# A change to a kernel

A Trainium2 kernel in raw Bass. Each change is traced through the code before it is run; then its result is given, and at the end why.

## The inputs

From the reference program:

~~~python
kernel_name = 'mk_metaformer_d4_conv_nhwc256_r4_afb31f'
~~~

The reference program's inputs, by name, type and shape:

~~~text
x: float32 [16, 16, 16, 64]
L0_conv_w1: float32 [64]
L0_conv_b1: float32 [1]
L0_conv_w2: float32 [64]
L0_conv_b2: float32 [1]
L0_conv_w3: float32 [64]
L0_conv_b3: float32 [1]
L0_ffn_attention_mask: float32 [8, 1, 1, 1024]
L0_ffn_wr: float32 [64, 1]
L0_ffn_br: float32 [1]
L0_ffn_w1: float32 [64, 256]
L0_ffn_b1: float32 [256]
L0_ffn_w2: float32 [256, 64]
L0_ffn_b2: float32 [64]
L1_conv_om_kernel: float32 [3, 3, 64, 27]
L1_conv_om_bias: float32 [27]
L1_conv_kernel: float32 [576, 64]
L1_conv_bias: float32 [64]
L1_ffn_gate_w: float32 [64, 8]
L1_ffn_gate_b: float32 [8]
L1_ffn_W1: float32 [8, 64, 128]
L1_ffn_b1: float32 [8, 128]
L1_ffn_W2: float32 [8, 128, 64]
L1_ffn_b2: float32 [8, 64]
L2_conv_W: float32 [64, 64]
L2_ffn_router_w: float32 [8, 64]
L2_ffn_w1: float32 [8, 64, 64]
L2_ffn_b1: float32 [8, 64]
L2_ffn_w2: float32 [8, 64, 64]
L2_ffn_b2: float32 [8, 64]
L3_conv_w: float32 [64, 64, 3, 3]
L3_conv_b: float32 [64]
L3_conv_u1: complex64 [64, 1, 1, 1]
L3_conv_u2: complex64 [1, 64, 1, 1]
L3_conv_u3: complex64 [1, 1, 3, 1]
L3_ffn_Wr: float32 [64, 8]
L3_ffn_br: float32 [8]
L3_ffn_ln_g: float32 [8, 64]
L3_ffn_ln_b: float32 [8, 64]
L3_ffn_W1: float32 [8, 64, 256]
L3_ffn_b1: float32 [8, 256]
L3_ffn_W2: float32 [8, 256, 64]
L3_ffn_b2: float32 [8, 64]
~~~

## The kernel

This version passes the check below. Parts that the changes do not touch are left out, as marked.

~~~python
from contextlib import ExitStack
import concourse.bass as bass
from concourse import mybir
F32 = mybir.dt.float32
F32R = mybir.dt.float32r
BF16 = mybir.dt.bfloat16
I32 = mybir.dt.int32
ALU = mybir.AluOpType
ACT = mybir.ActivationFunctionType
AX = mybir.AxisListType
P = 128
C = 64
IMG = 16
NT = 4
BLK = NT * P
PIX = IMG * IMG
E = 8
NB = 8
TAPS = 9
KEEP = PIX // 2 - 1
# ... lines 21 to 32 left out
def metaformer(nc, a, out):
    ctx = ExitStack()
    with ctx:
        def sb(name, shape, dt=F32):
            return ctx.enter_context(nc.sbuf_tensor(name, shape, dt))
        def sem(name):
            return ctx.enter_context(nc.semaphore(name))
        banks = ctx.enter_context(nc.psum_tensor("banks", [P, 8, 512], F32))
        bank = [banks[:, i, :] for i in range(8)]
        X = sb("X", [P, NB * NT, C])
        V = [sb(f"V{u}", [P, NT, C]) for u in range(2)]
        XN = sb("XN", [P, NT, C])
        VT = [sb(f"VT{u}", [C, BLK]) for u in range(2)]
# ... lines 46 to 57 left out
        yt = sb("yt", [P, PIX])
# ... lines 59 to 62 left out
        ident = sb("ident", [P, P])
        identb = sb("identb", [P, P], BF16)
        ones = sb("ones", [P, PIX])
# ... lines 66 to 68 left out
        before = sb("before", [P, 2, PIX])
# ... lines 70 to 87 left out
        Ex = view(scratch, 4 * BLK, (NT, PIX))
# ... lines 89 to 93 left out
        junk = sb("junk", [P, PIX])
# ... lines 95 to 103 left out
        tmp = sb("tmp", [P, NT, C])
# ... lines 105 to 121 left out
        S = view(scratch, 0, (3, 2, BLK))
# ... lines 123 to 131 left out
        b2 = {3: sb("b2_3", [E, C]), 5: sb("b2_5", [E, C]), 7: sb("b2_7", [E, C])}
        wgrow = sb("wgrow", [E, C])
        lng = sb("lng", [E, 2, C])
        lngT = sb("lngT", [P, 2, E])
        hid = view(scratch, 0, (4, BLK))
        lg = sb("lg", [P, NT, E])
        ex = sb("ex", [P, NT, E])
        mx = sb("mx", [P, NT])
        sc = sb("sc", [P, NT, E])
        oh1 = sb("oh1", [P, NT, E])
        oh2 = sb("oh2", [P, NT, E])
        l2 = sb("l2", [P, NT, E])
        zz = sb("zz", [P, NT])
        cw = [sb(f"cw{u}", [P, NT, E]) for u in range(2)]
# ... lines 146 to 152 stand in the diff
        sim = [view(region, 2 * BLK * (2 + u), (2, BLK)) for u in range(2)]
        tval = [sb(f"tval{u}", [P, NT, C]) for u in range(2)]
        Ko = sb("Ko", [C, C, TAPS])
        Ki = sb("Ki", [C, TAPS, C])
        Ki_hi = sb("Ki_hi", [P, TAPS, C], F32R)
        Ki_lo = sb("Ki_lo", [P, TAPS, C], F32R)
        c6b = sb("c6b", [P, C])
        ct = sb("ct", [C, BLK])
        ubc = sb("ubc", [P, 3, 2])
        va = sb("va", [C, 2])
        vb = sb("vb", [C, 2])
        vc = sb("vc", [P, 2, 3])
        dc = sb("dc", [P, 2, 2, 3])
# ... lines 166 to 196 left out
        v_turned = sem("v_turned")
        vt_ready = sem("vt_ready")
# ... lines 199 to 234 left out
        hat_made = sem("hat_made")
        hb_ready = sem("hb_ready")
        hb_done = sem("hb_done")
        z_psum = sem("z_psum")
        z_copied = sem("z_copied")
        ht_psum = sem("ht_psum")
        ht_ready = sem("ht_ready")
        xr_psum = sem("xr_psum")
        xr_ready = sem("xr_ready")
        yr_psum = sem("yr_psum")
        s_ready = sem("s_ready")
        s_used = sem("s_used")
        e_psum = sem("e_psum")
# ... lines 248 to 253 stand in the diff
        ch_act = sem("ch_act")
        sig_ready = sem("sig_ready")
        stored = sem("stored")
        x_v = a["x"].rearrange("b h w c -> (b h w) c").rearrange("(t p) c -> p t c", p=P)
        out_v = out.rearrange("b h w c -> (b h w) c").rearrange("(t p) c -> p t c", p=P)
        def row(ap):
            return ap.rearrange("(o n) -> o n", o=1)
        def col(ap):
            return ap.rearrange("(n o) -> n o", o=1)
        def bcast(ap, n):
            return row(ap).to_broadcast([n, ap.shape[0]])
        first_loads = [
            (gbias[:, 0:1], bcast(a["L0_conv_b1"], P)), (gbias[:, 1:2], bcast(a["L0_conv_b2"], P)),
            (gbias[:, 2:3], bcast(a["L0_conv_b3"], P)), (gbias[:, 3:4], bcast(a["L0_ffn_br"], P)),
            (Ko[:], a["L3_conv_w"].rearrange("o i h w -> o i (h w)")),
            (va[:], a["u1"]), (vb[:], a["u2"]),
            (ubc[:].rearrange("p h r -> p (h r)"), bcast(a["u3"].rearrange("h r -> (h r)"), P)),
        ]
        loads = [
            (W2b[:], a["L0_ffn_w2"].rearrange("(n p) c -> p n c", p=P)),
            (b1b[:], a["L0_ffn_b1"].rearrange("(n p) -> p n", p=P)), (b2b[:], row(a["L0_ffn_b2"])),
            (omb[:], col(a["L1_conv_om_bias"])),
# ... lines 276 to 282 stand in the diff
            (b2[5][:], a["L2_ffn_b2"]),
            (c6b[:], bcast(a["L3_conv_b"], P)),
            (Wg[7][:], a["L3_ffn_Wr"]), (bg[7][:], bcast(a["L3_ffn_br"], P)),
            (lng[:, 0, :], a["L3_ffn_ln_g"]), (lng[:, 1, :], a["L3_ffn_ln_b"]),
            (W2[7][:].rearrange("h (e j) c -> h e j c", j=2), a["L3_ffn_W2"].rearrange("e (j h) c -> h e j c", j=2)),
            (b1[7][:].rearrange("h (e j) -> h e j", j=2), a["L3_ffn_b1"].rearrange("e (j h) -> h e j", j=2)),
            (b2[7][:], a["L3_ffn_b2"]),
            (W2[5][0:C, :, 0:C], a["L2_ffn_w2"].rearrange("(n v) h c -> v h n c", v=2)[0]),
            (W2[5][C:P, :, C:2 * C], a["L2_ffn_w2"].rearrange("(n v) h c -> v h n c", v=2)[1]),
        ]
        for rows in (slice(0, C), slice(C, P)):
            first_loads += [
                (gcol[rows, 0:1], col(a["L0_conv_w1"])), (gcol[rows, 1:2], col(a["L0_conv_w2"])),
                (gcol[rows, 2:3], col(a["L0_conv_w3"])), (gcol[rows, 3:4], a["L0_ffn_wr"]),
            ]
            loads += [
# ... lines 299 to 304 stand in the diff
                (W1[5][rows].rearrange("c n (v h) -> c (n v) h", v=2), a["L2_ffn_w1"].rearrange("e c h -> c e h")),
                (W1[7][rows].rearrange("c (e j) h -> c e (j h)", j=2), a["L3_ffn_W1"].rearrange("e c h -> c e h")),
            ]
        def trips(eng, s, body):
            with eng.Fori(0, NB // 2 - 1) as i:
                body(i, s, s, 0)
            body(NB // 2 - 1, s, s + 1, NB)
        ctx.enter_context(nc.allow_non_contiguous_dma(reason="small vectors onto partitions"))
        block = ctx.enter_context(nc.Block())
        OFFS_PAIR = 0
        TAP_PAIR = (1, 1, 0, 0, 1, 1, 0, 0, 1)
        LAST_PAIR = (1, 0, 1, 0, 1, 0, 1, 0, 1)
        Z_PAIR = (1, 0, 1, 0)
        def pair(p):
# ... lines 319 to 322 left out
        def _(sp):
            for b in range(2):
                sp.dma_start(X[:, NT * b:NT * b + NT, :], x_v[:, NT * b:NT * b + NT, :]).then_inc(first_loaded, 16)
            for dst, src in first_loads:
                sp.dma_start(dst, src).then_inc(first_loaded, 16)
            for b in range(2, NB):
                sp.dma_start(X[:, NT * b:NT * b + NT, :], x_v[:, NT * b:NT * b + NT, :]).then_inc(x_loaded, 16)
# ... lines 330 to 332 left out
            with sp.Fori(0, NB) as b:
                sp.wait_ge(block_done, b + (7 * NB + 1 + CREDIT))
                sp.dma_start(out_v[:, bass.ds(b * NT, NT), :], X[:, bass.ds(b * NT, NT), :]).then_inc(stored, 16)
            sp.wait_ge(stored, 16 * NB)
        @block.gpsimd
        def _(pool):
            steps = [0]
            def link(ins):
                steps[0] += 1
                ins.then_inc(pool_step, 1)
                pool.wait_ge(pool_step, steps[0])
# ... lines 344 to 351 left out
            pool.memset(ident[:], 0.0)
            link(pool.memset(spread[:], 0.0))
            link(pool.affine_select(out=ident[:], in_=ident[:], compare_op=ALU.not_equal, fill=1.0, base=0,
                                    pattern=[[-1, P]], channel_multiplier=1))
            link(pool.tensor_copy(identb[:], ident[:]))
            pool.memset(before[:], 1.0).then_inc(consts_ready, 1)
            pool.wait_ge(consts_ready, 1)
            link(pool.affine_select(out=before[:], in_=before[:], compare_op=ALU.is_gt, fill=0.0, base=0,
                                    pattern=[[P, 2], [-1, PIX]], channel_multiplier=1))
# ... lines 361 to 385 left out
            def mul(out, x, y):
                link(pool.tensor_tensor(out, x, y, ALU.mult))
# ... lines 388 to 391 left out
            def over(v, n, axis):
                w = v.rearrange("p (o h w) -> p o h w", o=1, h=1) if axis == 0 else v.rearrange("p (o h w) -> p o h w", o=1, w=1)
                return w.to_broadcast([P, n, 3, 3])
            mhw = Mm[:].rearrange("p r (h w) -> p r h w", h=3)
            cp4 = cp[:].rearrange("p a r (h w) -> p a r h w", h=3)
            def products(v, axis):
                for r2 in range(2):
                    ins = pool.tensor_tensor(cp4[:, :, r2], mhw, over(v[:, r2], 2, axis), ALU.mult)
# ... lines 400 to 405 left out
            def front():
# ... lines 407 to 411 left out
                for r2 in range(2):
                    d2 = dc[:, 0].rearrange("p r (h w) -> p r h w", h=1).to_broadcast([P, 2, 3, 3])
                    ins = pool.tensor_tensor(cp4[:, r2], d2, over(dc[:, 1, r2], 2, 1), ALU.mult)
# ... lines 415 to 425 left out
            def times_q(t):
                for r2 in range(2):
                    ins = pool.tensor_tensor(cp[0:C, r2], t[:, r2:r2 + 1, :].to_broadcast([C, 2, TAPS]), qv[0:C], ALU.mult)
# ... lines 429 to 450 left out
            def inverse(j, norm, scale):
                if scale is None:
                    link(pool.tensor_scalar(factor(11), norm, 1e-12, None, ALU.add))
                else:
                    link(pool.tensor_scalar(factor(11), norm, scale, 1e-12, ALU.mult, ALU.add))
                link(pool.tensor_tensor(factor(j), factor(11), minus1[:], ALU.pow))
            def seg3(n):
# ... lines 458 to 471 left out
                pool.tensor_scalar(Mm[:].rearrange("p r k -> p (r k)"), msum[:, 0:2 * TAPS], factor(10), None, ALU.mult)
                pool.tensor_scalar(vc[:, 0], dc[:, 1, 0], factor(3), None, ALU.mult)
                pool.tensor_scalar(vc[:, 1], dc[:, 1, 1], factor(3), -1.0, ALU.mult, ALU.mult)
                link(pool.tensor_scalar(va[:], au[:], scl[0:C, 9:10], None, ALU.mult))
# ... lines 476 to 480 left out
            link(pool.tensor_scalar(vb[:, 1:2], vb[:, 1:2], -1.0, None, ALU.mult))
# ... lines 482 to 486 left out
            def sigma():
# ... lines 488 to 492 left out
                pool.tensor_tensor(invsig[:], factor(0), factor(1), ALU.mult).then_inc(sig_ready, 1)
            def prep(b, s):
# ... lines 495 to 505 left out
            def body(i, s, s_next, wrap):
                for u in range(2):
# ... lines 508 to 514 left out
                    if u == 0:
                        prep(i * 2 + 2 - wrap, s_next)
                    elif not wrap:
                        prep(i * 2 + 3, s)
# ... lines 519 to 530 left out
            prep(0, 0)
            for s in range(8):
                prep(1, s)
# ... lines 534 to 537 left out
                    powers(MOE0[s])
                if s == 6:
                    sigma()
                trips(pool, s, body)
        @block.scalar
        def _(act):
            def copy_turned(dst, ready):
                for h in range(2):
                    ins = act.activation(dst.rearrange("c (m h n) -> c m h n", m=2, h=2)[:, :, h, :],
                                         bank[6][h * C:(h + 1) * C, 0:2 * P].rearrange("c (m n) -> c m n", m=2), ACT.Copy)
                ins.then_inc(ready, 1)
            def pad(b, s, u):
                act.wait_ge(vt_ready, b + (NB * s + 1))
                act.activation(VP[u][:, :, 1:IMG + 1, 1:IMG + 1],
# ... lines 552 to 558 stand in the diff
                if s in SPLIT0:
                    copy_turned(VS[u][0:C], hi_ready)
                if s in PADDED and padded:
                    pad(b, s, u)
            def slot1(n):
                act.wait_ge(ch_pe, n * 3 + 3)
                act.activation(T1[:], bank[6][0:C, 256:256 + 2 * TAPS].rearrange("p (k r) -> p r k", r=2),
                               ACT.Copy).then_inc(ch_act, 1)
            def slot2(n):
                act.wait_ge(ch_pe, n * 3 + 4)
                v = bank[6][0:C, 256:256 + 2 * TAPS].rearrange("p (k r) -> p r k", r=2)
                act.activation(U[:, 0, :], v[:, 1, :], ACT.Copy, scale=-1.0)
                act.activation(U[:, 1:3, :], v, ACT.Copy).then_inc(ch_act, 1)
            def slot3(n):
                act.wait_ge(ch_pe, n * 3 + 5)
                act.activation(msum[:], bank[6][:, 280:280 + 2 * TAPS + 4], ACT.Copy).then_inc(ch_act, 1)
            def prep_ahead(i, u, s, s_next, wrap):
                if u == 0 and s_next < 8:
                    prep(i * 2 + 2 - wrap, s_next, 0)
                elif u == 1 and not wrap:
                    prep(i * 2 + 3, s, 1)
            def gate_stage(i, s, s_next, wrap):
                for u in range(2):
                    b = i * 2 + u
                    act.wait_ge(a_bias, b + 1)
                    for t in range(NT):
                        ins = act.activation(Ex[:, t, :], bank[2 * u][:, (t // 2) * PIX:(t // 2 + 1) * PIX], ACT.Exp,
# ... lines 586 to 593 left out
                    prep_ahead(i, u, s, s_next, wrap)
# ... lines 595 to 601 left out
            def topk_stage(i, s, s_next, wrap):
                for u in range(2):
# ... lines 604 to 608 left out
                    prep_ahead(i, u, s, s_next, wrap)
# ... lines 610 to 612 left out
            def hats_start(b):
                act.wait_ge(om_ready, b + 1)
                om = pair(OFFS_PAIR)[:, 1, 0:P].rearrange("p (t f) -> p t f", t=NT)
                act.activation(offs[:], om[:, :, 0:2 * TAPS], ACT.Copy)
# ... lines 617 to 623 left out
            def hats_part(g, v, q):
                act.wait_ge(hat_ready, g + (q + 1))
                act.activation(HB[v][:].rearrange("p n (a r) -> p a n r", a=2)[:, :, :, IMG * q:IMG * q + IMG],
                               (hats if q == 0 else rest)[:], ACT.Copy).then_inc(hb_ready, 1)
            def z_out(g, v, t):
                act.wait_ge(z_psum, g + 1)
                act.activation(Z[v][:, t, :].rearrange("p (h n) -> p h n", h=2),
                               pair(Z_PAIR[t])[:, :, 0:TAPS * C // 2], ACT.Copy).then_inc(z_copied, 1)
            def ht_out(g, slot, taps):
                act.wait_ge(ht_psum, g + 1)
                act.activation(HT[:, slot, 0:taps, :].rearrange("r k n -> r (k n)"),
                               bank[7][0:HAT, 0:taps * BLK // 2].bitcast(BF16), ACT.Copy).then_inc(ht_ready, 1)
            def xr_out(n, k):
                act.wait_ge(xr_psum, n + 1)
                act.wait_ge(s_ready, n + 1)
                act.activation(XR[:, k % 3, :], bank[0][:, :], ACT.Copy).then_inc(xr_ready, 1)
            def deform_start(s):
# ... lines 641 to 645 left out
                prep(1, s, 1)
# ... lines 647 to 655 left out
            def deform_stage(i, s, s_next, wrap):
                for u in range(2):
# ... lines 658 to 678 left out
                    if u == 0:
                        prep(i * 2 + 2 - wrap, s_next, 0, padded=False)
                    elif not wrap:
                        prep(i * 2 + 3, s, 1, padded=False)
# ... lines 683 to 703 left out
            def expert_stage(i, s, s_next, wrap):
                per = MOE[s]
                for u in range(2):
                    m = i * 2 + (MOE0[s] + u)
                    for c in range(per):
# ... lines 709 to 711 left out
                        if c == 1:
                            act.wait_ge(cw_turned, m + 1)
                            act.activation(cwT[:], bank[6][0:E, :], ACT.Copy).then_inc(cwt_ready, 1)
                        if s in STEP0 and u == 0 and c == per - 2:
                            slot2(i + STEP0[s])
                    prep_ahead(i, u, s, s_next, wrap)
            def similarities(m, u):
                for j in range(2):
                    act.wait_ge(e_psum, m + (j + 1))
                    act.activation(relu[u][:, j, :], bank[2 * u + j][:, :], ACT.Relu).then_inc(relu_ready, 1)
                act.wait_ge(relu_ready, m + 2)
                act.activation(sim[u].rearrange("p m n -> p (m n)"), relu[u].rearrange("p m n -> p (m n)"),
                               ACT.Square).then_inc(sim_ready, 1)
            def attention_stage(i, s, s_next, wrap):
# ... lines 726 to 731 stand in the diff
                    prep_ahead(i, u, s, s_next, wrap)
            act.preload_act_table(ACT.Exp)
            slot2(-1)
            act.wait_ge(ch_pe, 2)
            act.activation(msum[:, 0:2 * TAPS], bank[6][:, 280:280 + 2 * TAPS], ACT.Copy).then_inc(ch_act, 1)
            prep(0, 0, 0)
            prep(1, 0, 1)
            trips(act, 0, gate_stage)
            act.preload_act_table(ACT.Gelu_apprx_tanh)
            prep(1, 1, 1)
            trips(act, 1, topk_stage)
            act.preload_act_table(ACT.Exp)
            deform_start(2)
            trips(act, 2, deform_stage)
            act.preload_act_table(ACT.Gelu)
            for s, stage in enumerate((expert_stage, attention_stage, expert_stage, conv_stage, expert_stage), 3):
                prep(1, s, 1)
# ... lines 749 to 752 left out
        def _(pe):
# ... lines 754 to 758 left out
            for k in range(TAPS):
                ins = pe.transpose(bank[k // 8][0:C, (k % 8) * C:(k % 8 + 1) * C], Ko[:, :, k], ident[0:C, 0:C])
            ins.then_inc(set_pe, 1)
            def later_weights():
                pe.wait_ge(w_loaded, 16 * len(loads))
                pe.transpose(bank[2][0:C, 0:E], wgrow[:], ident[0:E, 0:E])
                for j in range(2):
                    ins = pe.transpose(bank[2][0:C, E * (j + 1):E * (j + 2)], lng[:, j, :], ident[0:E, 0:E])
# ... lines 767 to 777 left out
            def contract(vec):
                m = bank[6][:, 280:280 + 2 * TAPS]
                pe.matmul(m, vec[:, 0:1].to_broadcast([C, P]), U[:, 0:2, :].rearrange("p r k -> p (r k)"),
                          start=True, stop=False)
                pe.matmul(m, vec[:, 1:2].to_broadcast([C, P]), U[:, 1:3, :].rearrange("p r k -> p (r k)"),
# ... lines 783 to 803 left out
            def turn_v(b, s, u):
                if s or not isinstance(b, int) or b:
                    pe.wait_ge(vt_ready, b + NB * s)
# ... lines 807 to 809 left out
                for m in range(2):
                    ins = pe.transpose(bank[6][:, m * P:(m + 1) * P], V[u][:, 2 * m:2 * m + 2, :].rearrange("p t c -> p (t c)"),
                                       ident[:])
                ins.then_inc(v_turned, 1)
            def turn_xn(b, s, u):
                if s == 7:
                    pe.wait_ge(xn_ready, b + 1)
                    pe.wait_ge(vt_ready, b + (NB * s + 1))
                    for m in range(2):
                        ins = pe.transpose(bank[6][:, m * P:(m + 1) * P], XN[:, 2 * m:2 * m + 2, :].rearrange("p t c -> p (t c)"),
                                           ident[:])
                    ins.then_inc(xn_turned, 1)
            def prep(b, s, u):
                turn_v(b, s, u)
                turn_xn(b, s, u)
            def prep_ahead(part, i, u, s, s_next, wrap):
                if u == 0 and s_next < 8:
                    part(i * 2 + 2 - wrap, s_next, 0)
                elif u == 1 and not wrap:
                    part(i * 2 + 3, s, 1)
# ... lines 830 to 840 left out
            def gate_start(s):
                pe.wait_ge(vt_ready, 1)
                gate_rows(0, 0)
                prep(1, s, 1)
            def gate_stage(i, s, s_next, wrap):
                for u in range(2):
                    b = i * 2 + u
                    pe.wait_ge(vt_ready, b + 2)
# ... lines 849 to 855 left out
                    prep_ahead(prep, i, u, s, s_next, wrap)
            def topk_stage(i, s, s_next, wrap):
                for u in range(2):
                    b = i * 2 + u
                    pe.wait_ge(vt_ready, b + (NB * s + 1))
# ... lines 861 to 865 left out
                    pe.wait_ge(vt_ready, b + (NB * s + 2))
# ... lines 867 to 877 left out
                    prep_ahead(prep, i, u, s, s_next, wrap)
            def window(u, m, k):
                return VP[u][:, m, k // 3:k // 3 + IMG, k % 3:k % 3 + IMG]
            def offsets(v):
                om = pair(OFFS_PAIR)[0:3 * TAPS, 0, :]
                for k in range(TAPS):
                    pe.matmul(om, OMK_hi[:, k, :], window(v, slice(0, 2), k), start=(k == 0), stop=False)
                    ins = pe.matmul(om, OMK_lo[:, k, :], window(v, slice(0, 2), k), start=False, stop=(k == TAPS - 1))
                ins.then_inc(omt_psum, 1)
            def turn_offsets():
                for t in range(NT):
                    ins = pe.transpose(pair(OFFS_PAIR)[:, 1, 32 * t:32 * t + 3 * TAPS], omt[:, t * P:(t + 1) * P],
                                       ident[0:3 * TAPS, 0:3 * TAPS])
                ins.then_inc(om_ready, 1)
            def turn_output(dst):
                for h in range(2):
                    ins = pe.transpose(dst.rearrange("p (m h c) -> p h m c", m=2, h=2)[:, h], yt[:, h * P:(h + 1) * P], ident[:])
# ... lines 895 to 913 left out
            def gather(n, k, v):
                pe.wait_ge(s_ready, n + 1 + 3)
                for h in range(2):
                    for m in range(2):
                        ins = pe.matmul(bank[1][m * C:(m + 1) * C, 0:PIX], Z[v][:, 2 * m + h, k * C:(k + 1) * C],
                                        S[:, k % 3, h, m * PIX:(m + 1) * PIX], start=(k == 0 and h == 0),
                                        stop=(k == TAPS - 1 and h == 1), skip_group_check=True)
                ins.then_inc(s_used, 1)
            def deform_start(s):
# ... lines 923 to 929 left out
                prep(1, s, 1)
# ... lines 931 to 947 left out
            def deform_stage(i, s, s_next, wrap):
                for u in range(2):
# ... lines 950 to 1004 left out
                    if u == 0:
                        prep(i * 2 + 2 - wrap, s_next, 0)
                    elif not wrap:
                        prep(i * 2 + 3, s, 1)
# ... lines 1009 to 1015 left out
                    pe.wait_ge(vt_ready, b + (NB * s + 3) if more else NB * s + NB + 1)
# ... lines 1017 to 1044 left out
                    turn_output(bank[1][:, PIX:2 * PIX])
                    if not wrap:
                        turn_offsets()
            def logits(m, s, u):
                for t in range(NT):
                    v = VT[u][:, t * P:(t + 1) * P] if s == 7 else tokens(u, t)
                    ins = pe.matmul(bank[7][:, E * t:E * (t + 1)], v, Wg[s][:], start=True, stop=True)
                ins.then_inc(logits_ready, 1)
            def expert_start(s):
                logits(MOE0[s], s, 0)
                prep(1, s, 1)
            def expert_stage(i, s, s_next, wrap):
                per = MOE[s]
                for u in range(2):
# ... lines 1059 to 1061 left out
                    if more:
                        pe.wait_ge(vt_ready, b + (NB * s + 2))
# ... lines 1064 to 1072 left out
                    def second(c):
# ... lines 1074 to 1076 left out
                        for t in range(NT):
                            if c == 0:
                                pe.wait_ge(y_used, i * (2 * NT) + (NT * (MOE0[s] + u) + t + 1))
                            tok = slice(t * P, (t + 1) * P)
# ... lines 1081 to 1090 left out
                    for c in range(per):
                        if c + 1 < per:
                            first(c + 1)
                        if c == 0:
                            pe.wait_ge(cw_ready, m + 1)
                            pe.wait_ge(xt_ready if s == 7 else vt_ready, b + (2 if s == 7 else NB * s + 2) if more
# ... lines 1097 to 1101 left out
                            for t in range(NT):
                                ins = pe.transpose(bank[6][0:E, t * P:(t + 1) * P], cw[u][:, t, :], ident[:])
                            ins.then_inc(cw_turned, 1)
                        if c or s not in STEP0:
                            second(c)
                        if c == BIAS_AT[s]:
                            pe.wait_ge(cwt_ready, m + 1)
                            pe.wait_ge(lg_ready, m + (2 if more else 1))
                            for t in range(NT):
                                ins = pe.matmul(bank[7][:, 256 + t * C:256 + (t + 1) * C], cwT[:, t * P:(t + 1) * P], b2[s][:],
                                                start=True, stop=True)
                            ins.then_inc(b2_ready, 1)
                        if s in STEP0 and u == 0 and c == per - 3:
                            pe.wait_ge(cwt_ready, m + 1)
                            slot2(i + STEP0[s])
                        if s in STEP0 and u == 0 and c == per - 2:
                            pe.wait_ge(ch_act, i * 3 + (3 * STEP0[s] + 4))
                        if c == per - 2:
# ... lines 1120 to 1135 stand in the diff
            def attention_stage(i, s, s_next, wrap):
                for u in range(2):
                    b = i * 2 + u
                    if u == 0 or not wrap:
                        pe.wait_ge(vt_ready, b + (NB * s + 2))
                        pe.wait_ge(tval_ready, b + 1)
                        pe.wait_ge(relu_ready, i * 4 + (2 * u + 2))
                        attention_products(1 - u)
# ... lines 1144 to 1157 stand in the diff
                    pe.wait_ge(vp_ready, b + (NB + 1))
                    pe.wait_ge(block_done, b + (NB * s + 1))
                    for k in range(TAPS):
                        for j, kernel in enumerate((Ki_hi, Ki_lo)):
                            ins = pe.matmul(bank[4 + u][0:C, :], kernel[:, k, :], window(u, slice(0, 2), k),
                                            start=(k == 0 and j == 0), stop=(k == TAPS - 1 and j == 1))
                    ins.then_inc(y_ready, 1)
                    prep_ahead(prep, i, u, s, s_next, wrap)
                    pe.wait_ge(yt_ready, b + (NB + 1))
                    pe.matmul(bank[2 + u][:, PIX:PIX + 1], ones[0:C, 0:P], ones[0:C, 0:1], start=True, stop=True)
                    for t in range(NT):
                        ins = pe.transpose(bank[2 + u][:, t * C:(t + 1) * C], ct[:, t * P:(t + 1) * P], ident[0:C, 0:C])
                    ins.then_inc(y_turned, 1)
            prep(0, 0, 0)
            for s, stage in enumerate((gate_stage, topk_stage, deform_stage, expert_stage, attention_stage,
# ... lines 1173 to 1183 left out
                else:
                    if s == 1:
                        later_weights()
                    prep(1, s, 1)
                trips(pe, s, stage)
        @block.vector
        def _(vec):
# ... lines 1191 to 1196 left out
            def link(ins):
                mark(ins)
                settle()
# ... lines 1200 to 1211 left out
            for j, k in enumerate((0, 2, 3)):
                w = gcol[:, k:k + 1].to_broadcast([P, P])
# ... lines 1214 to 1226 left out
            def later_weights():
# ... lines 1228 to 1230 left out
                for rows in (slice(0, C), slice(C, P)):
                    mark(vec.tensor_copy(Ki_hi[rows], Ki[:]))
# ... lines 1233 to 1237 left out
                for rows in (slice(0, C), slice(C, P)):
                    mark(vec.tensor_tensor(Ki_lo[rows], Ki[:], Ki_hi[0:C].bitcast(F32), ALU.subtract))
# ... lines 1240 to 1242 left out
                for rows in (slice(0, C), slice(C, P)):
                    mark(vec.tensor_copy(Wg[5][rows], bank[2][0:C, 0:E]))
                    mark(vec.tensor_copy(lngT[rows], bank[2][0:C, E:3 * E].rearrange("c (j e) -> c j e", j=2)))
# ... lines 1246 to 1249 left out
                for e in range(E):
                    w = W1[7][:, 2 * e:2 * e + 2, :]
                    mark(vec.tensor_scalar(w, w, lngT[:, 0, e:e + 1], None, ALU.mult))
# ... lines 1253 to 1257 left out
            def stats_of(src, eps, ready):
                for t in range(NT):
                    mark(vec.bn_stats(stats[:, t, :], src(t)))
                settle()
                for t in range(NT):
                    mark(vec.bn_aggr(moments[:, t, :], stats[:, t, :]))
                settle()
                vec.tensor_scalar(vareps[:], moments[:, :, 1], eps, None, ALU.add).then_inc(ready, 1)
            def prep_stats(b, s):
                if s == 0 and not isinstance(b, int):
                    vec.wait_ge(x_loaded, 16 * (NB - 2))
                stats_of(lambda t: X[:, bass.ds(b * NT + t, 1), :].rearrange("p o c -> p (o c)"), EPS_OF[s], var_ready)
            def prep_norm(b, s, u):
# ... lines 1271 to 1277 stand in the diff
                    vec.wait_ge(v_ready, b + (NB * s + 1))
                    stats_of(lambda t: V[u][:, t, :], EPS_T, var2_ready)
                    vec.wait_ge(rstd2_ready, b + 1)
                    if not isinstance(b, int) or b:
                        vec.wait_ge(xn_turned, b)
                    for t in range(NT):
                        ins = vec.tensor_scalar(XN[:, t, :], V[u][:, t, :], moments[:, t, 0:1], rstd[:, t:t + 1],
                                                ALU.subtract, ALU.mult)
                    ins.then_inc(xn_ready, 1)
            def prep_split(b, s, u):
                if s in SPLIT0:
                    vec.wait_ge(hi_ready, b + (SPLIT0[s] + 1))
                    for h in range(2):
# ... lines 1291 to 1293 left out
                    ins.then_inc(xt_ready if s == 7 else vt_ready, 1)
# ... lines 1295 to 1305 left out
            def xblock(b):
                return X[:, bass.ds(b * NT, NT), :]
            def gate_stage(i, s, s_next, wrap):
                for u in range(2):
                    b = i * 2 + u
                    rows = bank[2 * u][:, :].rearrange("p (m n) -> p m n", m=2)
                    vec.wait_ge(a_rows, b + 1)
                    mark(vec.tensor_reduce(rowmax[:], rows, AX.X, ALU.max))
                    mark(vec.tensor_reduce(rowmin[:], rows, AX.X, ALU.min))
# ... lines 1315 to 1318 left out
                    mark(vec.tensor_scalar(xb1[:], x1[:], gbias[:, 0:1], None, ALU.mult))
                    settle()
                    for m in range(2):
                        mark(vec.tensor_scalar(phi[:, 2 * m:2 * m + 2], x1[:, 2 * m:2 * m + 2], hi1[:, m:m + 1], None, ALU.mult))
                        mark(vec.tensor_scalar(plo[:, 2 * m:2 * m + 2], x1[:, 2 * m:2 * m + 2], lo1[:, m:m + 1], None, ALU.mult))
# ... lines 1324 to 1328 left out
                    for t in range(NT):
                        m = t // 2
                        mark(vec.scalar_tensor_tensor(junk[:], bank[2 * u + 1][:, m * PIX:(m + 1) * PIX], gbias[:, 2:3],
                                                      Ex[:, t, :], ALU.add, ALU.mult, accum_out=num[:, t:t + 1]))
                        settle()
                    link(vec.reciprocal(den[:], den[:]))
                    vec.tensor_tensor(feats[:], num[:], den[:], ALU.mult).then_inc(a_feat, 1)
# ... lines 1336 to 1338 left out
                    for t in range(NT):
                        xt = X[:, bass.ds(b * NT + t, 1), :].rearrange("p o c -> p (o c)")
                        ins = vec.scalar_tensor_tensor(xt, V[u][:, t, :], gate[:, t:t + 1], xt, ALU.mult, ALU.add)
# ... lines 1342 to 1346 left out
            def topk_stage(i, s, s_next, wrap):
                for u in range(2):
# ... lines 1349 to 1351 left out
                    for t in range(NT):
                        mark(vec.scalar_tensor_tensor(Ex[:, t, 0:P], wrow[:, t * P:(t + 1) * P], 1.0, ident[:],
                                                      ALU.mult, ALU.mult, accum_out=wcol[:, t:t + 1]))
                    ahead(prep_stats, i, u, s, s_next, wrap)
                    settle()
                    for t in range(NT):
                        w = wrow[:, (t // 2) * PIX:(t // 2 + 1) * PIX]
                        mark(vec.scalar_tensor_tensor(Ex[:, t, :], w, wcol[:, t:t + 1], ones[:], ALU.is_gt, ALU.mult,
                                                      accum_out=above[:, t:t + 1]))
                    settle()
                    for t in range(NT):
                        w = wrow[:, (t // 2) * PIX:(t // 2 + 1) * PIX]
                        mark(vec.scalar_tensor_tensor(Ex[:, t, :], w, wcol[:, t:t + 1], before[:, t % 2, :], ALU.is_equal,
                                                      ALU.mult, accum_out=tied[:, t:t + 1]))
                    settle()
                    link(vec.tensor_tensor(above[:], above[:], tied[:], ALU.add))
                    mark(vec.scalar_tensor_tensor(coef[:], above[:], float(KEEP), wcol[:], ALU.is_lt, ALU.mult))
                    link(vec.tensor_tensor(XV[:], xblock(b), V[u][:], ALU.add))
# ... lines 1370 to 1372 left out
                    link(vec.tensor_tensor(tmp[:], bank[4 + u][:, 0:NT * C].rearrange("p (t c) -> p t c", t=NT),
                                           coef[:].rearrange("p (t o) -> p t o", o=1).to_broadcast([P, NT, C]), ALU.mult))
                    vec.tensor_tensor(xblock(b), XV[:], tmp[:], ALU.add).then_inc(block_done, 1)
# ... lines 1376 to 1378 left out
            def hats_distances(b):
                vec.wait_ge(emask_ready, b + 1)
                h5 = hats[:].rearrange("p a (m t k) g -> p a m t k g", m=2, t=2)
                for j in range(2):
                    for m in range(2):
                        off = offs[:, 2 * m:2 * m + 2, j:2 * TAPS:2].rearrange("p t (k o) -> p t k o", o=1)
                        mark(vec.tensor_tensor(h5[:, j, m], grid[:, j], off.to_broadcast([P, 2, TAPS, IMG]), ALU.add))
                settle()
                vec.nop().then_inc(dist_ready, 1)
                link(vec.tensor_scalar(mask[:], emask[:], 1.0, 0.5, ALU.add, ALU.mult))
                mark(vec.reciprocal(mask[:], mask[:]))
            def hats_masked(b):
                vec.wait_ge(hat_made, b + 1)
                settle()
                link(vec.tensor_tensor(hats[:, 0], hats[:, 0],
                                       mask[:].rearrange("p t (k o) -> p (t k) o", o=1).to_broadcast([P, NT * TAPS, IMG]),
                                       ALU.mult))
# ... lines 1396 to 1409 left out
            def products(n, k, p):
# ... lines 1411 to 1413 left out
                xr = XR[:, k % 3, :].rearrange("p (o n) -> p o n", o=1).to_broadcast([P, 2, BLK])
                vec.tensor_tensor(S[:, k % 3], pair(p), xr, ALU.mult).then_inc(s_ready, 1)
# ... lines 1416 to 1425 left out
            def deform_stage(i, s, s_next, wrap):
                for u in range(2):
# ... lines 1428 to 1458 left out
                    vec.tensor_scalar(yt[:], bank[1][:, 0:PIX], kcb[:], None, ALU.add).then_inc(yt_ready, 1)
                    vec.wait_ge(y_turned, b + 1)
                    vec.tensor_tensor(xblock(b), xblock(b), bank[1][:, PIX:2 * PIX].rearrange("p (t c) -> p t c", t=NT),
# ... lines 1462 to 1464 left out
            def wide(ap):
                return ap.rearrange("p (t o) -> p t o", o=1).to_broadcast([P, NT, E])
            def choose(m, s):
                vec.wait_ge(logits_ready, m + 1)
                raw = bank[7][:, 0:NT * E].rearrange("p (t e) -> p t e", t=NT)
                if s != 5:
                    link(vec.tensor_tensor(sc[:], raw, bg[s][:].rearrange("p (o e) -> p o e", o=1).to_broadcast([P, NT, E]),
                                           ALU.add))
                    raw = sc[:]
                link(vec.tensor_reduce(mx[:], raw, AX.X, ALU.max))
                link(vec.tensor_tensor(lg[:], raw, wide(mx[:]), ALU.subtract))
                vec.nop().then_inc(lg_ready, 1)
                link(vec.scalar_tensor_tensor(sc[:], lg[:], 0.0, prio[:], ALU.is_equal, ALU.mult))
                link(vec.tensor_reduce(mx[:], sc[:], AX.X, ALU.max))
                link(vec.tensor_tensor(oh1[:], sc[:], wide(mx[:]), ALU.is_equal))
                link(vec.scalar_tensor_tensor(l2[:], oh1[:], -1e30, lg[:], ALU.mult, ALU.add))
                link(vec.tensor_reduce(mx[:], l2[:], AX.X, ALU.max))
                link(vec.tensor_tensor(oh2[:], l2[:], wide(mx[:]), ALU.is_equal))
                link(vec.tensor_tensor(sc[:], oh2[:], prio[:], ALU.mult))
                link(vec.tensor_reduce(mx[:], sc[:], AX.X, ALU.max))
                link(vec.tensor_tensor(oh2[:], sc[:], wide(mx[:]), ALU.is_equal))
                link(vec.tensor_tensor(oh1[:], oh1[:], oh2[:], ALU.add))
            def weigh(m, s, u):
                vec.wait_ge(ex_ready, m + 1)
                link(vec.tensor_reduce(zz[:], ex[:], AX.X, ALU.add))
                mark(vec.tensor_tensor(oh1[:], oh1[:], ex[:], ALU.mult))
                link(vec.reciprocal(zz[:], zz[:]))
                link(vec.tensor_tensor(cw[u][:], oh1[:], wide(zz[:]), ALU.mult))
                if s != 3:
                    link(vec.tensor_reduce(zz[:], cw[u][:], AX.X, ALU.add))
                    link(vec.tensor_scalar(zz[:], zz[:], 1e-12, None, ALU.max))
                    link(vec.reciprocal(zz[:], zz[:]))
                    link(vec.tensor_tensor(cw[u][:], cw[u][:], wide(zz[:]), ALU.mult))
# ... lines 1498 to 1505 left out
            def expert_stage(i, s, s_next, wrap):
                per = MOE[s]
                for u in range(2):
# ... lines 1509 to 1514 left out
                    if s == 5:
                        link(vec.tensor_tensor(XV[:], xblock(b), V[u][:], ALU.add))
# ... lines 1517 to 1525 left out
                    for t in range(NT):
                        mark(vec.tensor_tensor(prod[:, t], bank[2 + t][:, :].rearrange("p (e c) -> p e c", e=E),
                                               cw[u][:, t, :].rearrange("p (e o) -> p e o", o=1).to_broadcast([P, E, C]), ALU.mult))
                        settle()
                        vec.sem_inc(y_used, 1)
                    for t in range(NT):
                        mark(vec.tensor_reduce(summed[:, t, :], prod[:, t].rearrange("p e c -> p c e"), AX.X, ALU.add))
                    settle()
                    vec.tensor_tensor(xblock(b), XV[:], summed[:], ALU.add).then_inc(block_done, 1)
                    rewind()
                    vec.wait_ge(block_done, b + (NB * s + 1 + CREDIT))
            def attention_values(b, u):
                link(vec.tensor_tensor(tmp[:], V[u][:], V[u][:], ALU.mult))
                link(vec.tensor_reduce(ssq[:], tmp[:], AX.X, ALU.add))
# ... lines 1540 to 1547 stand in the diff
                for u in range(2):
                    b = i * 2 + u
                    ahead(prep_stats, i, u, s, s_next, wrap)
                    if u == 0 or not wrap:
# ... lines 1552 to 1558 stand in the diff
                    vec.wait_ge(block_done, b + (NB * s + 1 + CREDIT))
            def conv_stage(i, s, s_next, wrap):
                for u in range(2):
                    b = i * 2 + u
                    ahead(prep_stats, i, u, s, s_next, wrap)
                    link(vec.tensor_tensor(tmp[:], xblock(b), c6b[:].rearrange("p (o c) -> p o c", o=1).to_broadcast([P, NT, C]),
                                           ALU.add))
                    ahead(prep_norm, i, u, s, s_next, wrap)
                    ahead(prep_split, i, u, s, s_next, wrap)
                    vec.wait_ge(y_ready, b + (NB + 1))
                    vec.tensor_copy(ct[:], bank[4 + u][0:C, :]).then_inc(yt_ready, 1)
                    vec.wait_ge(sig_ready, 1)
                    vec.wait_ge(y_turned, b + (NB + 1))
                    vec.scalar_tensor_tensor(xblock(b), bank[2 + u][:, 0:PIX].rearrange("p (t c) -> p t c", t=NT),
                                             invsig[:, 0:1], tmp[:], ALU.mult, ALU.add).then_inc(block_done, 1)
                    rewind()
                    vec.wait_ge(block_done, b + (NB * s + 1 + CREDIT))
            prep_stats(0, 0)
            prep_norm(0, 0, 0)
            prep_split(0, 0, 0)
            rewind()
            for s, stage in enumerate((gate_stage, topk_stage, deform_stage, expert_stage, attention_stage,
                                       expert_stage, conv_stage, expert_stage)):
                if s == 2:
                    deform_start(s)
                elif s in MOE:
                    expert_start(s)
                else:
                    if s == 1:
                        later_weights()
                    prep_stats(1, s)
                    prep_norm(1, s, 1)
                    prep_split(1, s, 1)
                    if s == 4:
                        attention_values(0, 0)
                    rewind()
                trips(vec, s, stage)
_SPLIT = {"L3_conv_u1": "u1", "L3_conv_u2": "u2", "L3_conv_u3": "u3"}
_UNUSED = ("L0_ffn_attention_mask",)
def kernel(**inputs):
    import numpy as _np
    import concourse.bacc as _bacc
    from concourse import mybir as _mybir
    from concourse.bass_utils import run_bass_kernel_spmd as _run
    nc = _bacc.Bacc("TRN2", target_bir_lowering=False, num_devices=1)
    arrays, args = {}, {}
    for name, value in inputs.items():
        if name in _UNUSED:
            continue
        v = _np.ascontiguousarray(value)
        if name in _SPLIT:
            name = _SPLIT[name]
# ... lines 1611 to 1617 left out
~~~

## The check

Each version is built for the chip and then run in the instruction-level simulator with its race detector on. The run must end, and the outputs must be finite and agree with the reference within bounds. A version can fail by a data race, a semaphore race, a deadlock, NaN or inf, wrong values, a read of memory that it has not written, or a refusal by the build. The simulator fills memory that was never written with NaN and refuses most reads of bytes that still belong to an earlier tile.

## Change 1, to the kernel above

~~~diff
--- before.py
+++ after.py
@@ -146,7 +146,9 @@
         cwT = sb("cwT", [E, BLK])
         prod = view(scratch, 4 * BLK, (NT, E, C))
         summed = sb("summed", [P, NT, C])
-        We = sb("We", [C, C])
+        We = sb("We", [P, C])
+        VM = [sb(f"VM{u}", [P, PIX]) for u in range(2)]
+        ya = sb("ya", [P, PIX])
         ssq = sb("ssq", [P, NT])
         inv2 = [sb(f"inv2{u}", [P, NT]) for u in range(2)]
         relu = [view(region, 2 * BLK * u, (2, BLK)) for u in range(2)]
@@ -248,6 +250,8 @@
         t_psum = sem("t_psum")
         relu_ready = sem("relu_ready")
         sim_ready = sem("sim_ready")
+        ya_psum = sem("ya_psum")
+        ya_ready = sem("ya_ready")
         tval_ready = sem("tval_ready")
         ch_req = sem("ch_req")
         ch_pe = sem("ch_pe")
@@ -276,7 +280,6 @@
             (bg[3][:], bcast(a["L1_ffn_gate_b"], P)),
             (W2[3][:], a["L1_ffn_W2"].rearrange("e h c -> h e c")),
             (b1[3][:], a["L1_ffn_b1"].rearrange("e h -> h e")), (b2[3][:], a["L1_ffn_b2"]),
-            (We[:], a["L2_conv_W"]),
             (wgrow[:], a["L2_ffn_router_w"]),
             (b1[5][0:C], a["L2_ffn_b1"].rearrange("(n v) h -> v h n", v=2)[0]),
             (b1[5][C:P], a["L2_ffn_b1"].rearrange("(n v) h -> v h n", v=2)[1]),
@@ -299,6 +302,7 @@
                 (OMK[rows], a["L1_conv_om_kernel"].rearrange("h w c f -> c (h w) f")),
                 (KC[rows], a["L1_conv_kernel"].rearrange("(k c) f -> c k f", c=C)),
                 (kcb[rows], col(a["L1_conv_bias"])),
+                (We[rows], a["L2_conv_W"]),
                 (Wg[3][rows], a["L1_ffn_gate_w"]),
                 (W1[1][rows], a["L0_ffn_w1"].rearrange("c (n p) -> c n p", p=P)),
                 (W1[3][rows], a["L1_ffn_W1"].rearrange("e c h -> c e h")),
@@ -552,7 +556,9 @@
                                VS[u][:].rearrange("c (m y x) -> c m y x", m=2, y=IMG), ACT.Copy).then_inc(vp_ready, 1)
             def prep(b, s, u, padded=True):
                 act.wait_ge(v_turned, b + (NB * s + 1 + CREDIT))
-                if s in (4, 7):
+                if s == 4:
+                    act.activation(VM[u][:], bank[6][:, 0:PIX], ACT.Copy).then_inc(vt_ready, 1)
+                if s == 7:
                     copy_turned(VT[u][:], vt_ready)
                 if s == 7:
                     act.wait_ge(xn_turned, b + 1)
@@ -726,6 +732,8 @@
                 for u in range(2):
                     if u == 0 or not wrap:
                         similarities(i * 4 + 2 * (u + 1), 1 - u)
+                    act.wait_ge(ya_psum, i * 2 + (u + 1))
+                    act.activation(ya[:], bank[4 + u][:, 0:PIX], ACT.Copy).then_inc(ya_ready, 1)
                     prep_ahead(i, u, s, s_next, wrap)
             def conv_stage(i, s, s_next, wrap):
                 for u in range(2):
@@ -1120,16 +1128,18 @@
                             prep_ahead(turn_v, i, u, s, s_next, wrap)
                     prep_ahead(turn_xn, i, u, s, s_next, wrap)
             def attention_products(u):
-                for t in range(NT):
-                    ins = pe.matmul(bank[7][:, 256 + t * C:256 + (t + 1) * C], VT[u][:, t * P:(t + 1) * P], We[:],
-                                    start=True, stop=True)
+                image = [slice(m * C, (m + 1) * C) for m in range(2)]
+                for h in range(2):
+                    for m in range(2):
+                        ins = pe.matmul(bank[2 * u + m][:, h * PIX:(h + 1) * PIX], VM[u][image[m], h * P:(h + 1) * P],
+                                        VM[u][image[m], :], start=True, stop=True)
+                        if h:
+                            ins.then_inc(e_psum, 1)
+                for h in range(2):
+                    for m in range(2):
+                        ins = pe.matmul(bank[7 if m == 0 else 6][:, 256 + h * C:256 + (h + 1) * C],
+                                        VM[u][image[m], h * P:(h + 1) * P], We[image[m], :], start=True, stop=True)
                 ins.then_inc(t_psum, 1)
-                for t in range(NT):
-                    m = t // 2
-                    ins = pe.matmul(bank[2 * u + m][:, (t % 2) * PIX:(t % 2 + 1) * PIX], VT[u][:, t * P:(t + 1) * P],
-                                    VT[u][:, m * PIX:(m + 1) * PIX], start=True, stop=True)
-                    if t % 2:
-                        ins.then_inc(e_psum, 1)
             def attention_start(s):
                 attention_products(0)
                 prep(1, s, 1)
@@ -1144,14 +1154,17 @@
                     pe.wait_ge(block_done, b + (NB * s + 1))
                     pe.wait_ge(sim_ready, b + 1)
                     pe.wait_ge(tval_ready, b + 1)
-                    for t in range(NT):
-                        m = t // 2
-                        for j in range(2):
-                            o = j * PIX + (t % 2) * P
-                            ins = pe.matmul(bank[4 + u][:, t * C:(t + 1) * C], sim[u][:, m, o:o + P], tval[u][:, 2 * m + j, :],
-                                            start=(j == 0), stop=(j == 1))
+                    for j in range(2):
+                        for m in range(2):
+                            ins = pe.matmul(bank[4 + u][m * C:(m + 1) * C, 0:PIX], tval[u][:, 2 * m + j, :],
+                                            sim[u][:, m, j * PIX:(j + 1) * PIX], start=(j == 0), stop=(j == 1),
+                                            skip_group_check=True)
+                    ins.then_inc(ya_psum, 1)
+                    prep_ahead(prep, i, u, s, s_next, wrap)
+                    pe.wait_ge(ya_ready, b + 1)
+                    for h in range(2):
+                        ins = pe.transpose(bank[4 + u][:, PIX + h * P:PIX + (h + 1) * P], ya[:, h * P:(h + 1) * P], ident[:])
                     ins.then_inc(y_ready, 1)
-                    prep_ahead(prep, i, u, s, s_next, wrap)
             def conv_stage(i, s, s_next, wrap):
                 for u in range(2):
                     b = i * 2 + u
@@ -1271,7 +1284,8 @@
                 vec.wait_ge(rstd_ready, b + (NB * s + 1))
                 vec.wait_ge(v_turned, b + (NB * s + 1))
                 for t in range(NT):
-                    ins = vec.tensor_scalar(V[u][:, t, :], X[:, bass.ds(b * NT + t, 1), :].rearrange("p o c -> p (o c)"),
+                    place = 2 * (t % 2) + t // 2 if s == 4 else t
+                    ins = vec.tensor_scalar(V[u][:, place, :], X[:, bass.ds(b * NT + t, 1), :].rearrange("p o c -> p (o c)"),
                                             moments[:, t, 0:1], rstd[:, t:t + 1], ALU.subtract, ALU.mult)
                 ins.then_inc(v_ready, 1)
                 if s == 7:
@@ -1540,8 +1554,11 @@
                 link(vec.tensor_scalar(ssq[:], ssq[:], 1e-12, None, ALU.max))
                 link(vec.reciprocal(inv2[u][:], ssq[:]))
                 vec.wait_ge(t_psum, b + 1)
-                vec.tensor_tensor(tval[u][:], bank[7][:, 256:512].rearrange("p (t c) -> p t c", t=NT), scale_of(u),
-                                  ALU.mult).then_inc(tval_ready, 1)
+                for m in range(2):
+                    inv = inv2[u][:].rearrange("p (h m o) -> p h m o", m=2, o=1)[:, :, m].to_broadcast([P, 2, C])
+                    ins = vec.tensor_tensor(tval[u][:, 2 * m:2 * m + 2, :],
+                                            bank[7 if m == 0 else 6][:, 256:256 + P].rearrange("p (t c) -> p t c", t=2), inv, ALU.mult)
+                ins.then_inc(tval_ready, 1)
             def scale_of(u):
                 return inv2[u][:].rearrange("p (t o) -> p t o", o=1).to_broadcast([P, NT, C])
             def attention_stage(i, s, s_next, wrap):
@@ -1552,7 +1569,9 @@
                         attention_values(b + 1, 1 - u)
                     ahead(prep_norm, i, u, s, s_next, wrap)
                     vec.wait_ge(y_ready, b + 1)
-                    link(vec.tensor_tensor(tmp[:], bank[4 + u][:, 0:256].rearrange("p (t c) -> p t c", t=NT), scale_of(u), ALU.mult))
+                    turned = bank[4 + u][:, PIX:2 * PIX].rearrange("p (h m c) -> p h m c", h=2, m=2)
+                    link(vec.tensor_tensor(tmp[:].rearrange("p (m h) c -> p h m c", m=2), turned,
+                                           inv2[u][:].rearrange("p (h m o) -> p h m o", m=2, o=1).to_broadcast([P, 2, 2, C]), ALU.mult))
                     vec.tensor_tensor(xblock(b), xblock(b), tmp[:], ALU.add).then_inc(block_done, 1)
                     ahead(prep_split, i, u, s, s_next, wrap)
                     rewind()
~~~

### Trace

1. Hunks in order.
   - `We` becomes `[P, C]`; new SBUF tensors are `VM[2]` `[P, 256]` and `ya` `[P, 256]`.
   - New semaphores `ya_psum` and `ya_ready`.
   - The single `We` load becomes one load per 64-row half.
   - ACT `prep`, s=4: one copy `bank[6][:, 0:256]` to `VM[u]`, inc `vt_ready`.
   - ACT `attention_stage`: wait `ya_psum`, copy `bank[4+u][:, 0:256]` to `ya`, inc `ya_ready`.
   - PE `attention_products`: similarities into banks 2u and 2u+1; value products into bank 7 (m=0) and bank 6 (m=1), columns 256:384.
   - PE `attention_stage`: channel-major output in bank 4+u columns 0:256, turned into columns 256:512; `prep_ahead` now sits between the two.
   - DVE `prep_norm`: at s=4 tile t goes to place `2*(t%2)+t//2`.
   - DVE `attention_values`: two multiplies, from bank 7 and bank 6.
   - DVE `attention_stage`: reads `bank[4+u][:, 256:512]`.

2. Loads and space. `loads` loses one entry and gains two; the printed wait is `16 * len(loads)`, so it follows the count. Both halves of `We` are written before use after that wait. SBUF grows by 3 × 1024 = 3072 bytes per partition; `We` keeps its 256 bytes per partition. The total cannot be formed from the printed lines.

3. Layout. With t = 2m+h, the place is 2h+m: t=0,1,2,3 go to 0,2,1,3. `turn_v` takes places 2h and 2h+1 together, so partition m*64+c and column h*128+p hold image m, channel c, pixel h*128+p. `VM[u][image[m], ...]` is then one image. `ssq` and `inv2` are indexed by (h m), which is how the new `rearrange("p (h m o) -> p h m o", m=2, o=1)` reads them. `tval` slot 2m+h takes bank columns 256+h*64. The final multiply writes `(m h)` from `(h m)`, restoring X's order. Values agree.

4. Similarities. `sim[p, m, h*256+n]` pairs pixel h*128+p with n. The output sums over j of `tval[:, 2m+j]` against `sim[:, m, j*256:(j+1)*256]`, giving [c, n] on partitions m*64 onward. The two m groups open at once lie in different quadrants (0–1 and 2–3), and the Trainium skill's PSUM page makes `first_mm` clearing per bank and quadrant. The groups do not disturb each other.

5. Row tiles. m=0 contracts partitions 0:64 and m=1 partitions 64:128. Could the two row tiles write one bank together? Similarities use bank 2u+0 for m=0 and 2u+1 for m=1; value products use 7 and 6. `bank[7 if m == 0 else 6]` closes this. Operands start on the same partitions, 0 or 64, and every DVE multiply that the change rewrites has one PSUM input.

6. Counts. `e_psum` rises twice per block, at h=1 for m=0 and m=1, matching `e_psum, m + (j + 1)`. `t_psum` rises once, on the last matmul; MATMULs complete in program order. `vt_ready` rises once per s=4 block. `ya_psum` reaches 1, 2, ..., 8, and ACT waits `i*2+(u+1)`: 1 at the start, 5 at i=2,u=0, 8 at the end. PE waits `ya_ready, b + 1`, the same numbers.

7. Deadlock through the moved `prep_ahead`? For b=0, PE issues products(1), output(0), then `turn_v(2)`, which needs V of block 2. DVE makes it in `prep_norm` after `attention_values(1)`, before `wait_ge(y_ready, 1)`. ACT does similarities(1), then the `ya` copy, then `prep(2)`. `ya_psum` precedes `turn_v(2)` on PE, so nothing waits backwards. At i=3,u=1 `prep_ahead` does nothing. No cycle.

8. Buffer reuse. `ya` for b+1 is written after `ya_psum` b+2, which follows the transposes of b on PE. `VM[u]` for b+2 is written after `v_turned` of b+2, which follows products(b). Bank 4+u is rewritten at b+2 after the printed `block_done` wait. These close.

9. Bank 6, the new sharing. Columns 0:256 belong to `turn_v` and the ACT copy; columns 256:384 are now read by DVE in `attention_values`. Does anything keep PE and ACT out of bank 6 during that read? Middle trip, i=1,u=0: DVE runs `attention_values(3, 1)`, then `prep_norm` of block 4. `turn_v(4)` needs that V, so it follows the read, the DVE queue being FIFO. At i=3,u=0 the order is `attention_values(7)` then block 0 of s=5. The loop is ordered.

10. Start of the stage. PE: `attention_products(0)` then `prep(1, s, 1)`. DVE at s=4: `prep_stats(1, s)`, `prep_norm(1, s, 1)`, `prep_split(1, s, 1)`, and only then `attention_values(0, 0)`. The order is reversed from the loop: V of block 1 is ready before `tval` of block 0 is read.
    - `turn_v(1)` waits `vt_ready` 1+32 = 33, met by VM of block 0. Its lines 807–809 are left out; it must wait for V of block 1, which `ins.then_inc(v_ready, 1)` signals before `attention_values(0, 0)` begins.
    - Then PE writes bank 6 columns 0:256 on all partitions, and ACT reads them after `v_turned`.
    - DVE meanwhile links the square, reduction, maximum and reciprocal, waits `t_psum` 1, and reads bank 7, then bank 6 columns 256:384.
    - The first `tval_ready` wait on PE is in `attention_stage`, after `prep(1)`. In the printed lines nothing orders the DVE read of bank 6 against `turn_v(1)` or the ACT copy.

11. Is it harmless because the columns are disjoint? The PSUM page says two engines on one bank and quadrant collide even at disjoint columns, reads against reads included. The kernel's own lines guard this elsewhere: PE waits `lg_ready` before writing bank 7 columns 256 onward. Before the change the read was wholly in bank 7, which `turn_v` does not touch. Durations: two fp32 transposes plus a 256-column ACT copy against four linked DVE steps and one short multiply are comparable, so overlap is plausible but not certain.

12. Other users of bank 6 above column 256 are the `slot` steps, printed in `expert_stage` under `s in STEP0`; s=4 runs a different stage. The end of stage 3 and its hand-over are partly left out, and no fault shows there.

13. Weighing. Values, counts, space growth and liveness hold. The one fault found is the unordered bank 6 sharing at the attention start, between the DVE read of block 0's value product and block 1's transposes and copy. The forecast is a PSUM bank conflict; the doubt is whether the accesses, disjoint in bytes, are judged by bank and whether they meet in time.

Verdict before the run: it fails with a data race (chance of passing: 40 in 100).

### Result

The version failed with a data race.

~~~text
PsumBankConflict: PSUM bank conflict (core 0): DVE READ(banks) and the earlier Activation READ(banks) both use PSUM bank 6, partitions 0-31, and nothing orders them: the earlier instruction is Activation instruction #469 and engine DVE is only synchronized with Activation instructions through #468.
Prior Instruction I-2418 : ACT Activation wait:S[v_turned]>=36 out=[dt.float32@VM1_set:[[256, 128], [1, 256]]] in=[dt.float32@banks_set+3072:[[4096, 128], [1, 256]], 0, 1, 0] func=ActivationFunctionType.Copy  update:S[vt_ready]++1
Current Instruction I-8071 : DVE TensorTensor out=[dt.float32@tval0_set+128:[[256, 128], [1, 128]]] in=[dt.float32@banks_set+3328:[[4096, 128], [1, 128]], dt.float32@inv20_set+1:[[4, 128], [2, 2], [0, 64]]] op=AluOpType.mult  update:S[tval_ready]++1
~~~

## Trying a fix

Step 10 found this: the ACT copy into `VM1_set` is `prep(1, s, 1)`, and the `tval0_set` multiply reading bank 6 is `attention_values(0, 0)`. A repair must finish that read before `v_ready` releases block 1's transposes, which the loop's order already does.

~~~diff
--- before.py
+++ after.py
@@ -1607,8 +1607,8 @@
                         later_weights()
                     prep_stats(1, s)
+                    if s == 4:
+                        attention_values(0, 0)
                     prep_norm(1, s, 1)
                     prep_split(1, s, 1)
-                    if s == 4:
-                        attention_values(0, 0)
                     rewind()
                 trips(vec, s, stage)
~~~

The bank 6 read now precedes block 1's `v_ready` in the DVE queue, so `turn_v(1)` and the ACT copy follow it. Its `t_psum` wait needs only block 0's products, which PE issues before `prep(1, s, 1)`, so no cycle appears. Counts and space stay unchanged, and `moments` is untouched by `attention_values`. The remaining doubt is a second bank 6 conflict at a left-out hand-over, or in the loop, that this one hid. Chance of passing: 82 in 100.

The patched version passed the check.

The run confirms that DVE's reordering removes the reported conflict; the patched version was not run on a chip. It cures the fault by order and gives up the chance to normalise block 1 before block 0's values at this stage's start. "A repair must finish that read before `v_ready`" is too strong: PE could wait `tval_ready` before `prep(1, s, 1)`. That `v_ready` releases the transposes rests on left-out lines 807–809.

## Why change 1 failed

The deciding rule is the Trainium skill's PSUM page: two engines in one bank and quadrant collide, ScalarE read against VectorE read included, at disjoint columns too. Before the change the value product lay wholly in bank 7, which `turn_v` does not write, so the start's order did no harm. A chip would be harmed when the reads overlap.

The trace in hindsight. The forecast was right. Steps 10 and 11 decided it. Step 12 is false: "Other users of bank 6 above column 256 are the `slot` steps" omits the `cw` transposes, which write `bank[6][0:E, t * P:(t + 1) * P]`, columns 256:512 for t=2 and 3, and the copy of `bank[6][0:E, :]`. Of the slots only `slot2` is printed in `expert_stage`. Steps 9 and 10 rest on the left-out wait in `turn_v`; the patched version's pass agrees with them. The first result settles step 13's doubt: accesses disjoint in bytes are judged by bank and partitions, and missing order suffices without overlap in time being shown. The pass showed no second fault.

To carry over. When a change moves a product into a PSUM bank that other work uses, such as another block's transposes and copies, check the order of every read and write by another engine, by bank and quadrant, in the set-up before the loop as well as in the loop, even where the columns are disjoint.
